# Two pre-norm residual graph layers: leaky-ReLU attention, then adjacency propagation

A Trainium2 kernel in Tile, and a series of changes to it. Each change is traced through the code, then its result is given.

For each of 32 batches the kernel normalises `x`, forms q and k scores on TensorE, and ranks the columns by q so that the leaky-ReLU softmax becomes prefix and suffix sums over sorted value rows. `scatter` writes the value rows to DRAM in rank order, `scan` and `sums` add them block by block with carry rows, and `gather`, `share` and `turn` bring each column's result back into `x`. A second normalisation and a matmul with the squared adjacency (`propagate`, `finish`) complete the batch. Every step has a time relative to `t0 = b * T`; the steps are sorted by time and then by insertion, so several batches are interleaved. Pools with a fixed number of slots per tag hold the tiles, and the framework derives every semaphore and slot wait from the tile accesses.

## The reference

~~~python
import numpy as np
import jax
import jax.numpy as jnp
def _softmax(x, axis=-1):
    return jax.nn.softmax(x, axis=axis)
def _gelu(x):
    return jax.nn.gelu(x, approximate=True)
def _silu(x):
    return jax.nn.silu(x)
def _sigmoid(x):
    return jax.nn.sigmoid(x)
def _layernorm(x, axis=-1, eps=1e-5):
    m = jnp.mean(x, axis=axis, keepdims=True)
    v = jnp.var(x, axis=axis, keepdims=True)
    return (x - m) / jnp.sqrt(v + eps)
def _scatter_add(tgt, idx, src, axis=0):
    return tgt.at[idx].add(src)
def _segment_sum(src, seg, n):
    return jax.ops.segment_sum(src, seg, n)
kernel_name = 'mk_adj_preln_d2_adj_1024_4aee23'
def setup_inputs(seed: int = 0):
    np.random.seed(seed)
    _w = jnp.asarray
    def _rec_inputs():
        import jax
        import jax.numpy as jnp
        _gk = jax.random.key(seed)
        x = -0.0003929 + 0.9999 * jax.random.normal(jax.random.fold_in(_gk, 1), (32, 512, 1024), jnp.float32)
        _a = jax.random.bernoulli(jax.random.fold_in(_gk, 2), 0.015625, (512, 512))
        _a = jnp.logical_or(_a, jnp.swapaxes(_a, -1, -2))
        _a = jnp.logical_or(_a, jnp.eye(512, dtype=bool))
        _af = _a.astype(jnp.float32)
        _af = _af * jax.random.uniform(jax.random.fold_in(_gk, 3), (512, 512), jnp.float32, 0.05, 0.198159)
        adj = _af
        return x, adj
    x, adj = _rec_inputs()
    def _L0_gnn_setup():
        import jax, jax.numpy as jnp
        import numpy as np
        NEG_SLOPE = 0.01
        key = jax.random.key(seed)
        k1, k2, k3, k4, k5 = jax.random.split(key, 5)
        B, C, N, O = (32, 512, 1024, 512)
        x = jax.random.normal(k1, (B, C, N), dtype=jnp.float32)
        wq = jax.random.normal(k2, (C,), dtype=jnp.float32) * (1.0 / np.sqrt(C))
        wk = jax.random.normal(k3, (C,), dtype=jnp.float32) * (1.0 / np.sqrt(C))
        wm = jax.random.normal(k4, (O, C), dtype=jnp.float32) * (1.0 / np.sqrt(C))
        bm = jax.random.normal(k5, (O,), dtype=jnp.float32) * 0.01
        return {'x': x, 'wq': wq, 'wk': wk, 'wm': wm, 'bm': bm}
    _L0_gnn_all = _L0_gnn_setup()
    _L0_gnn_in = {k: v for k, v in _L0_gnn_all.items() if k in ('wq', 'wk', 'bm', )}
    del _L0_gnn_all
    def _L1_gnn_setup():
        import jax, jax.numpy as jnp
        import numpy as np
        DIM = 199
        K_HOP = 3
        def _khop_support(n, k):
            A = np.eye(n, dtype=np.float64)
            idx = np.arange(n)
            A[idx, (idx + 1) % n] = 1.0
            A[(idx + 1) % n, idx] = 1.0
            S = np.linalg.matrix_power(A, k)
            return (S > 0).astype(np.float32)
        key = jax.random.key(seed)
        kx, kk = jax.random.split(key)
        batch, n, f = (256, DIM, 1024)
        x = jax.random.normal(kx, (batch, n, f), dtype=jnp.float32)
        support = jnp.asarray(_khop_support(n, K_HOP))
        limit = float(np.sqrt(6.0 / (n + n)))
        kernel = jax.random.uniform(kk, (n, n), minval=-limit, maxval=limit, dtype=jnp.float32)
        bias = jnp.zeros((f,), dtype=jnp.float32)
        return {'x': x, 'support': support, 'kernel': kernel, 'bias': bias}
    _L1_gnn_all = _L1_gnn_setup()
    _L1_gnn_in = {k: v for k, v in _L1_gnn_all.items() if k in ('bias', )}
    del _L1_gnn_all
    return {
        "x": x,
        "adj": adj,
        "L0_gnn_wq": _L0_gnn_in["wq"],
        "L0_gnn_wk": _L0_gnn_in["wk"],
        "L0_gnn_bm": _L0_gnn_in["bm"],
        "L1_gnn_bias": _L1_gnn_in["bias"],
    }
def reference(x, adj, L0_gnn_wq, L0_gnn_wk, L0_gnn_bm, L1_gnn_bias):
    import jax
    import jax.numpy as jnp
    def _L0_gnn_ref(x, wq, wk, wm, bm):
        import jax, jax.numpy as jnp
        import numpy as np
        NEG_SLOPE = 0.01
        q = jnp.einsum('c,bcn->bn', wq, x)
        k = jnp.einsum('c,bcn->bn', wk, x)
        scores = q[:, None, :] + k[:, :, None]
        scores = jnp.where(scores > 0, scores, NEG_SLOPE * scores)
        att = jax.nn.softmax(scores, axis=-1)
        agg = jnp.einsum('bcn,bmn->bcm', x, att)
        out = jnp.einsum('oc,bcm->bom', wm, agg) + bm[None, :, None]
        return jax.nn.relu(out)
    def _L1_gnn_ref(x, support, kernel, bias):
        import jax, jax.numpy as jnp
        import numpy as np
        DIM = 199
        K_HOP = 3
        def _khop_support(n, k):
            A = np.eye(n, dtype=np.float64)
            idx = np.arange(n)
            A[idx, (idx + 1) % n] = 1.0
            A[(idx + 1) % n, idx] = 1.0
            S = np.linalg.matrix_power(A, k)
            return (S > 0).astype(np.float32)
        W = support * kernel
        out = jnp.einsum('bnf,nm->bmf', x, W)
        out = out + bias
        return out
    h = jnp.maximum(_layernorm(x, axis=-1), 0.0)
    x = x + _L0_gnn_ref(h, L0_gnn_wq, L0_gnn_wk, adj, L0_gnn_bm)
    h = jnp.maximum(_layernorm(x, axis=-1), 0.0)
    x = x + _L1_gnn_ref(h, adj, adj, L1_gnn_bias)
    return x
~~~

## The kernel

This version passes the check below.

~~~python
from contextlib import ExitStack
import concourse.bass as bass
import concourse.tile as tile
from concourse import mybir
from concourse.bass import ts
from concourse.masks import make_identity, make_lower_triangular, make_upper_triangular
from concourse._compat import with_exitstack
F32 = mybir.dt.float32
BF16 = mybir.dt.bfloat16
U32 = mybir.dt.uint32
AF = mybir.ActivationFunctionType
ALU = mybir.AluOpType
AX = mybir.AxisListType
P = 128
HALF = 512
SLOPE = 0.01
EPS = 1e-5
DATA = 126
SPLIT = 31
ROUND = 12582912.0
FAR = -1.0e30
@with_exitstack
def kernel_body(
    ctx: ExitStack,
    tc: tile.TileContext,
    x: bass.AP,
    adj: bass.AP,
    wq: bass.AP,
    wk: bass.AP,
    bm: bass.AP,
    bias: bass.AP,
    out: bass.AP,
):
    nc = tc.nc
    B, C, N = x.shape
    NC = C // P
    NN = N // P
    NH = N // HALF
    NB = N // DATA + 1
    W = C + 1
    const = ctx.enter_context(tc.tile_pool(name="const", bufs=1))
    xp = ctx.enter_context(tc.tile_pool(name="xp", bufs=4 * NC))
    hp = ctx.enter_context(tc.tile_pool(name="hp", bufs=NC))
    vp = ctx.enter_context(tc.tile_pool(name="vp", bufs=5))
    vsp = ctx.enter_context(tc.tile_pool(name="vsp", bufs=1))
    tp = ctx.enter_context(tc.tile_pool(name="tp", bufs=3))
    gp = ctx.enter_context(tc.tile_pool(name="gp", bufs=2))
    rp = ctx.enter_context(tc.tile_pool(name="rp", bufs=4))
    wp = ctx.enter_context(tc.tile_pool(name="wp", bufs=1))
    sp = ctx.enter_context(tc.tile_pool(name="sp", bufs=2))
    dr = ctx.enter_context(tc.tile_pool(name="dr", bufs=1, space=bass.MemoryType.DRAM))
    ps = ctx.enter_context(tc.tile_pool(name="ps", bufs=2, space=bass.MemoryType.PSUM))
    ps_s = ctx.enter_context(tc.tile_pool(name="ps_s", bufs=1, space=bass.MemoryType.PSUM))
    adjn = gp.tile([P, NC, C], F32, tag="G", name="adjn")
    nc.sync.dma_start(adjn, adj.rearrange("(r p) c -> p r c", p=P))
    wqk = const.tile([P, NC, 2], F32, name="wqk")
    nc.scalar.dma_start(wqk[:, :, 0], wq.rearrange("(c p) -> p c", p=P))
    nc.scalar.dma_start(wqk[:, :, 1], wk.rearrange("(c p) -> p c", p=P))
    bm_sb = const.tile([P, NC], F32, name="bm_sb")
    nc.scalar.dma_start(bm_sb, bm.rearrange("(c p) -> p c", p=P))
    bias_sb = const.tile([P, N], F32, name="bias_sb")
    nc.scalar.dma_start(bias_sb, bias.partition_broadcast(P))
    ident = const.tile([P, P], F32, name="ident")
    make_identity(nc, ident)
    before = const.tile([P, P], F32, name="before")
    make_lower_triangular(nc, before, diag=False)
    mask_b = const.tile([P, P], F32, name="mask_b")
    make_upper_triangular(nc, mask_b, diag=False)
    nc.vector.memset(mask_b[:, 0:1], 1.0)
    mask_a = const.tile([P, P], F32, name="mask_a")
    make_lower_triangular(nc, mask_a, diag=True)
    nc.vector.memset(mask_a[:, 32:33], 1.0)
    ones = const.tile([P, P], F32, name="ones")
    nc.vector.memset(ones, 1.0)
    eps_sb = const.tile([P, 1], F32, name="eps_sb")
    nc.vector.memset(eps_sb, EPS)
    nbm = const.tile([P, NC], F32, name="nbm")
    nc.vector.tensor_scalar(nbm, bm_sb, -1.0, None, ALU.mult)
    vds = [dr.tile([NB * P, W], F32, name=f"vd_{i}") for i in range(2)]
    tds = [dr.tile([NB * P, 2 * W], F32, name=f"td_{i}") for i in range(2)]
    qds = [dr.tile([NN, P], F32, name=f"qd_{i}") for i in range(2)]
    pad = vp.tile([P, W], F32, tag="v", name="pad")
    nc.vector.memset(pad, 0.0)
    nc.vector.memset(pad[:, C : C + 1], FAR)
    for i in range(2):
        for h in range(NB):
            nc.sync.dma_start(vds[i][ts(h, P), :], pad)
    wmT = const.tile([P, NC, C], F32, name="wmT")
    for c in range(NC):
        pt = ps.tile([P, HALF], F32, tag="mm", name=f"pt_{c}")
        for o in range(NC):
            nc.tensor.transpose(pt[:, ts(o, P)], adjn[:, o, ts(c, P)], ident)
        nc.vector.tensor_copy(wmT[:, c, :], pt)
    wsq = const.tile([P, NC, C], F32, name="wsq")
    nc.gpsimd.tensor_tensor(wsq, adjn, adjn, ALU.mult)
    steps = []
    def at(t, f, *args):
        steps.append((t, len(steps), f, args))
    class Batch:
        pass
    def load(s):
        s.x = []
        for c in range(NC):
            t = xp.tile([P, N], F32, tag="x", name=f"x_{s.b}_{c}")
            nc.sync.dma_start(t, x[s.b, ts(c, P), :])
            s.x.append(t)
    def stats(s, layer, c):
        if c == 0:
            s.mv = sp.tile([P, NC, 2], F32, tag=f"mv{layer}", name=f"mv{layer}_{s.b}")
        st = sp.tile([P, NH, 6], F32, tag=f"st{layer}", name=f"st{layer}_{s.b}_{c}")
        for i in range(NH):
            nc.vector.bn_stats(st[:, i, :], s.x[c][:, ts(i, HALF)])
        nc.vector.bn_aggr(s.mv[:, c, :], st.rearrange("p i s -> p (i s)"))
    def norm(s, layer):
        std = sp.tile([P, NC], F32, tag=f"std{layer}", name=f"std{layer}_{s.b}")
        nc.scalar.activation(std, s.mv[:, :, 1], AF.Sqrt, bias=eps_sb)
        s.rstd = sp.tile([P, NC], F32, tag=f"rstd{layer}", name=f"rstd{layer}_{s.b}")
        nc.vector.reciprocal(s.rstd, std)
        s.nmr = sp.tile([P, NC], F32, tag=f"nmr{layer}", name=f"nmr{layer}_{s.b}")
        nc.vector.scalar_tensor_tensor(s.nmr, s.mv[:, :, 0], -1.0, s.rstd, ALU.mult, ALU.mult)
        s.h = []
    def relu(s, layer, c):
        h = hp.tile([P, N], F32, tag=f"h{layer}", name=f"h{layer}_{s.b}_{c}")
        nc.scalar.activation(
            h, s.x[c], AF.Relu, bias=s.nmr[:, c : c + 1], scale=s.rstd[:, c : c + 1]
        )
        s.h.append(h)
        if layer == 0:
            nc.gpsimd.tensor_scalar(
                s.x[c], s.x[c], bm_sb[:, c : c + 1], 1.0, ALU.add, ALU.mult
            )
        else:
            nc.gpsimd.tensor_tensor(s.x[c], s.x[c], bias_sb, ALU.add)
    def scores(s):
        pq = ps_s.tile([P, NN, 2], F32, tag="small", name=f"pq_{s.b}")
        for j in range(NN):
            for c in range(NC):
                nc.tensor.matmul(
                    pq[:, j, :], s.h[c][:, ts(j, P)], wqk[:, c, :],
                    start=(c == 0), stop=(c == NC - 1),
                )
        s.qk = sp.tile([P, 2, NN], F32, tag="qk", name=f"qk_{s.b}")
        nc.vector.tensor_copy(s.qk, pq.rearrange("p j t -> p t j"))
        pr = ps_s.tile([NN, P], F32, tag="small", name=f"pr_{s.b}")
        nc.tensor.transpose(pr, s.qk[:, 0, :], ident)
        qt = sp.tile([NN, P], F32, tag="qt", name=f"qt_{s.b}")
        nc.vector.tensor_copy(qt, pr)
        qd = qds[s.b % 2]
        nc.sync.dma_start(qd, qt)
        s.qrow = wp.tile([P, N], F32, tag="qrow", name=f"qrow_{s.b}")
        nc.sync.dma_start(s.qrow, qd.rearrange("j p -> (j p)").partition_broadcast(P))
    def factors(s):
        qmax = sp.tile([P, 1], F32, tag="qmax", name=f"qmax_{s.b}")
        nc.vector.tensor_reduce(qmax, s.qrow, AX.X, ALU.max)
        s.nq = sp.tile([P, 2], F32, tag="nq", name=f"nq_{s.b}")
        nc.vector.tensor_scalar(s.nq[:, 0:1], qmax, -1.0, None, ALU.mult)
        nc.vector.tensor_scalar(s.nq[:, 1:2], qmax, -SLOPE, None, ALU.mult)
        top = sp.tile([P, NN], F32, tag="top", name=f"top_{s.b}")
        nc.vector.tensor_scalar(top, s.qk[:, 1, :], qmax, 0.0, ALU.add, ALU.max)
        s.B = sp.tile([P, NN], F32, tag="B", name=f"B_{s.b}")
        nc.scalar.activation(s.B, top, AF.Exp, scale=SLOPE - 1.0)
        s.cnt = sp.tile([P, 3, NN], F32, tag="cnt", name=f"cnt_{s.b}")
        s.sgn = sp.tile([P, NN], F32, tag="sgn", name=f"sgn_{s.b}")
    def rank(s, j):
        qc = s.qk[:, 0, j : j + 1]
        junk = wp.tile([P, N], BF16, tag="junk", name=f"junk_{s.b}_{j}")
        first = 0.0
        if j:
            nc.vector.tensor_scalar(
                junk[:, 0 : j * P], s.qrow[:, 0 : j * P], qc, None, ALU.is_le, ALU.add,
                accum_out=s.cnt[:, 0, j : j + 1],
            )
            first = s.cnt[:, 0, j : j + 1]
        nc.vector.tensor_scalar(
            junk[:, j * P :], s.qrow[:, j * P :], qc, first, ALU.is_lt, ALU.add,
            accum_out=s.cnt[:, 1, j : j + 1],
        )
        nc.vector.scalar_tensor_tensor(
            junk[:, ts(j, P)], s.qrow[:, ts(j, P)], qc, before, ALU.is_equal, ALU.mult,
            accum_out=s.cnt[:, 2, j : j + 1],
        )
    def low(s, j):
        junk = wp.tile([P, N], BF16, tag="junk2", name=f"junk2_{s.b}_{j}")
        nc.scalar.activation(
            junk, s.qrow, AF.Sign, bias=s.qk[:, 1, j : j + 1], accum_out=s.sgn[:, j : j + 1]
        )
    def rows_of(rk, name, b):
        t = sp.tile([P, NN], F32, tag="it", name=f"it{name}_{b}")
        nc.vector.tensor_scalar(
            t, rk, 1.0 / DATA, 0.5 / DATA - 0.5, ALU.mult, ALU.add
        )
        nc.vector.tensor_scalar(t, t, ROUND, -ROUND, ALU.add, ALU.add)
        g = sp.tile([P, NN], F32, tag="ig", name=f"ig{name}_{b}")
        nc.vector.scalar_tensor_tensor(g, t, -float(DATA), rk, ALU.mult, ALU.add)
        nc.vector.tensor_scalar(g, g, SPLIT - 0.5, 1.0, ALU.is_gt, ALU.add)
        nc.vector.scalar_tensor_tensor(t, t, 2.0, rk, ALU.mult, ALU.add)
        idx = sp.tile([P, NN], U32, tag=f"idx{name}", name=f"idx{name}_{b}")
        nc.vector.tensor_tensor(idx, t, g, ALU.add)
        return idx
    def to_rows(s):
        rk = sp.tile([P, NN], F32, tag="rk", name=f"rk_{s.b}")
        nc.vector.tensor_tensor(rk, s.cnt[:, 1, :], s.cnt[:, 2, :], ALU.add)
        s.idx = rows_of(rk, "q", s.b)
    def from_rows(s):
        rk = sp.tile([P, NN], F32, tag="rk2", name=f"rk2_{s.b}")
        nc.vector.tensor_scalar(rk, s.sgn, -0.5, N / 2.0, ALU.mult, ALU.add)
        nc.vector.tensor_scalar(rk, rk, ROUND, -ROUND, ALU.add, ALU.add)
        s.idg = rows_of(rk, "r", s.b)
    def value(s, j):
        pv = ps.tile([P, HALF], F32, tag="mm", name=f"pv_{s.b}_{j}")
        for c in range(NC):
            nc.tensor.matmul(
                pv, s.h[c][:, ts(j, P)], wmT[:, c, :], start=(c == 0), stop=(c == NC - 1)
            )
        s.pv[j] = pv
    def spread(s, j):
        v = vp.tile([P, W], F32, tag="v", name=f"v_{s.b}_{j}")
        nc.gpsimd.tensor_copy(v[:, C:W], s.qk[:, 0, j : j + 1])
        nc.scalar.copy(v[:, 0:C], s.pv.pop(j))
        s.v[j] = v
    def scatter(s, j):
        nc.gpsimd.indirect_dma_start(
            vds[s.b % 2][:, :], bass.IndirectOffsetOnAxis(ap=s.idx[:, j : j + 1], axis=0),
            s.v.pop(j)[:, :], None,
        )
    def fetch(s):
        s.vs = vsp.tile([P, NB, W], F32, tag="vs", name=f"vs_{s.b}")
        for h in range(NB):
            g = h // 2 if h % 2 == 0 else NB - 1 - h // 2
            nc.sync.dma_start(s.vs[:, g, :], vds[s.b % 2][ts(g, P), :])
    def weights(s):
        s.w = sp.tile([P, 2, NB], F32, tag="w", name=f"w_{s.b}")
        nc.scalar.activation(s.w[:, 0, :], s.vs[:, :, C], AF.Exp, bias=s.nq[:, 0:1])
        nc.scalar.activation(
            s.w[:, 1, :], s.vs[:, :, C], AF.Exp, bias=s.nq[:, 1:2], scale=SLOPE
        )
        e = sp.tile([P, 2, NB], F32, tag="e", name=f"e_{s.b}")
        nc.vector.memset(e, 0.0)
        for h in range(NB - 2, -1, -1):
            nc.vector.tensor_tensor(
                e[:, 0, h : h + 1], e[:, 0, h + 1 : h + 2], s.w[:, 0, h + 1 : h + 2], ALU.add
            )
        for h in range(1, NB):
            nc.vector.tensor_tensor(
                e[:, 1, h : h + 1], e[:, 1, h - 1 : h], s.w[:, 1, h - 1 : h], ALU.add
            )
        pd = ps_s.tile([P, 2, NB], F32, tag="small", name=f"pd_{s.b}")
        for k, mask in enumerate((mask_a, mask_b)):
            nc.tensor.matmul(pd[:, k, :], mask, s.w[:, k, :], start=True, stop=False)
            nc.tensor.matmul(pd[:, k, :], ones, e[:, k, :], start=False, stop=True)
        s.den = sp.tile([P, 2, NB], F32, tag="den", name=f"den_{s.b}")
        nc.vector.tensor_copy(s.den, pd)
        nc.gpsimd.memset(s.vs[32:33, NB - 1, 0:C], 0.0)
        nc.gpsimd.memset(s.vs[0:1, 0, 0:C], 0.0)
    def stationary(s, i):
        s.sm[i] = []
        for k, (mask, h, row) in enumerate(((mask_a, NB - 1 - i, 32), (mask_b, i, 0))):
            m = sp.tile([P, P], F32, tag="sm", name=f"sm_{s.b}_{i}_{k}", bufs=6)
            nc.vector.tensor_scalar(
                m, mask, s.w[:, k, h : h + 1], ident[:, row : row + 1], ALU.mult, ALU.add
            )
            s.sm[i].append(m)
    def scan(s, i):
        s.pt[i] = []
        for k, h in enumerate((NB - 1 - i, i)):
            p = ps.tile([P, C], F32, tag="sc", name=f"sc_{s.b}_{i}_{k}", bufs=3)
            nc.tensor.matmul(p, s.sm[i][k], s.vs[:, h, 0:C], start=True, stop=True)
            s.pt[i].append(p)
        s.sm.pop(i)
    def sums(s, i):
        for k, h in enumerate((NB - 1 - i, i)):
            t = tp.tile([P, W], F32, tag="t", name=f"t_{s.b}_{i}_{k}")
            if k == 0:
                nc.vector.tensor_copy(t[:, 0:C], s.pt[i][k])
            else:
                nc.scalar.copy(t[:, 0:C], s.pt[i][k])
            if i < NB - 1:
                row, to = (32, h - 1) if k == 0 else (0, h + 1)
                nc.gpsimd.tensor_copy(s.vs[row : row + 1, to, 0:C], t[row : row + 1, 0:C])
            nc.gpsimd.tensor_copy(t[:, C:W], s.den[:, k, h : h + 1])
            nc.sync.dma_start(tds[s.b % 2][ts(h, P), k * W : (k + 1) * W], t)
        s.pt.pop(i)
    def gather(s, j):
        if j % 4 == 0:
            s.g[j // 4] = gp.tile([P, 4, 2 * W], F32, tag="G", name=f"g_{s.b}_{j // 4}")
        nc.gpsimd.indirect_dma_start(
            s.g[j // 4][:, j % 4, :], None,
            tds[s.b % 2][:, :], bass.IndirectOffsetOnAxis(ap=s.idg[:, j : j + 1], axis=0),
        )
    def share(s, i):
        g = s.g[i]
        bb = s.B[:, 4 * i : 4 * i + 4]
        den = sp.tile([P, 4], F32, tag="dn", name=f"dn_{s.b}_{i}")
        nc.vector.tensor_tensor(den, g[:, :, 2 * W - 1], bb, ALU.mult)
        nc.vector.tensor_tensor(den, den, g[:, :, W - 1], ALU.add)
        rd = sp.tile([P, 2, 4], F32, tag="rd", name=f"rd_{s.b}_{i}")
        nc.vector.reciprocal(rd[:, 0, :], den)
        nc.vector.tensor_tensor(rd[:, 1, :], rd[:, 0, :], bb, ALU.mult)
        s.r[i] = []
        for j in range(4):
            r = rp.tile([P, C], F32, tag="r", name=f"r_{s.b}_{i}_{j}")
            nc.scalar.mul(r, g[:, j, 0:C], rd[:, 0, j : j + 1])
            nc.vector.scalar_tensor_tensor(
                r, g[:, j, W : W + C], rd[:, 1, j : j + 1], r, ALU.mult, ALU.add
            )
            s.r[i].append(r)
    def turn(s, i, o):
        pt = ps.tile([P, HALF], F32, tag="tr", name=f"tr_{s.b}_{i}_{o}")
        for j in range(4):
            nc.tensor.transpose(pt[:, ts(j, P)], s.r[i][j][:, ts(o, P)], ident)
        xh = s.x[o][:, ts(i, HALF)]
        nc.vector.scalar_tensor_tensor(xh, pt, nbm[:, o : o + 1], xh, ALU.max, ALU.add)
    def propagate(s, c, i):
        pg = ps.tile([P, HALF], F32, tag="mm", name=f"pg_{s.b}_{c}_{i}")
        for r in range(NC):
            nc.tensor.matmul(
                pg, wsq[:, r, ts(c, P)], s.h[r][:, ts(i, HALF)],
                start=(r == 0), stop=(r == NC - 1),
            )
        s.pg[c, i] = pg
    def finish(s, c, i):
        xh = s.x[c][:, ts(i, HALF)]
        nc.vector.tensor_tensor(xh, xh, s.pg.pop((c, i)), ALU.add)
        if i == NH - 1:
            nc.sync.dma_start(out[s.b, ts(c, P), :], s.x[c])
    T = 76.0
    for b in range(B):
        s = Batch()
        s.b, s.pv, s.v, s.sm, s.pt, s.g, s.r, s.pg = b, {}, {}, {}, {}, {}, {}, {}
        t0 = b * T
        at(t0 - 65, load, s)
        for c in range(NC):
            at(t0 - 52 + 3 * c, stats, s, 0, c)
            at(t0 - 30 + 2 * c, relu, s, 0, c)
        at(t0 - 38, norm, s, 0)
        at(t0 - 17, scores, s)
        at(t0 - 8, factors, s)
        for j in range(NN):
            at(t0 - 7 + 2 * j, rank, s, j)
            at(t0 - 6 + 2 * j, low, s, j)
            at(t0 + 5 * j, value, s, j)
            at(t0 + 5 * j + 4.5, spread, s, j)
            at(t0 + max(5 * j + 5.5, 11 + j), scatter, s, j)
        at(t0 + 9, to_rows, s)
        at(t0 + 11, from_rows, s)
        at(t0 + 46, fetch, s)
        at(t0 + 66, weights, s)
        for i in range(NB):
            at(t0 + 70 + 4.5 * i, stationary, s, i)
            at(t0 + 76.1 + 4.5 * i, scan, s, i)
            at(t0 + 78.5 + 4.5 * i, sums, s, i)
        for j in range(NN):
            at(t0 + 118 + 1.5 * j, gather, s, j)
        for i in range(2):
            at(t0 + 126 + 7 * i, share, s, i)
            for o in range(NC):
                at(t0 + 132 + 7 * i + o, turn, s, i, o)
        for c in range(NC):
            at(t0 + 152 + 2 * c, stats, s, 1, c)
            at(t0 + 162 + 2 * c, relu, s, 1, c)
        at(t0 + 160, norm, s, 1)
        for c in range(NC):
            for i in range(NH):
                u = 2 * c + i
                at(t0 + 195 + 4.1 * u, propagate, s, c, i)
                at(t0 + 199 + 4.1 * u, finish, s, c, i)
    steps.sort(key=lambda e: e[:2])
    with tc.manual_schedule():
        for _, _, f, args in steps:
            f(*args)
_INS = ["x", "adj", "L0_gnn_wq", "L0_gnn_wk", "L0_gnn_bm", "L1_gnn_bias"]
def kernel(**inputs):
    import numpy as _np
    import concourse.bacc as _bacc
    import concourse.tile as _tile
    from concourse import mybir as _mybir
    from concourse.bass_utils import run_bass_kernel_spmd as _run
    nc = _bacc.Bacc("TRN2", target_bir_lowering=False, num_devices=1)
    arrays, args = {}, []
    for name in _INS:
        a = _np.ascontiguousarray(inputs[name])
        arrays[f"in_{name}_dram"] = a
        args.append(
            nc.dram_tensor(f"in_{name}_dram", a.shape, _mybir.dt.from_np(a.dtype), kind="ExternalInput").ap()
        )
    shape = inputs["x"].shape
    args.append(nc.dram_tensor("out_0_dram", shape, _mybir.dt.float32, kind="ExternalOutput").ap())
    with _tile.TileContext(nc) as tc:
        kernel_body(tc, *args)
    r = _run(nc, [arrays], core_ids=[0])
    return r.results[0]["out_0_dram"]
~~~

## The check

Each version is built for the chip and then run in the instruction-level simulator with its race detector on. The run must end, and the outputs must be finite and agree with the reference within bounds. A version can fail by a data race (a PSUM bank conflict among them), a semaphore race, a deadlock, NaN or inf, wrong values, a read of memory that it has not written, or a refusal by the build. The simulator fills memory that was never written with NaN and refuses most reads of bytes that still belong to an earlier tile. Tile gives a tile its slot at its first write; tiles of one tag take their slots in the order in which the code first writes them, while other ready work may be reordered; a deadlock over slots is found when the kernel is built.

## Change 1, to the kernel above

~~~diff
--- before.py
+++ after.py
@@ -157,7 +157,7 @@
         nc.vector.tensor_scalar(s.nq[:, 1:2], qmax, -SLOPE, None, ALU.mult)
         top = sp.tile([P, NN], F32, tag="top", name=f"top_{s.b}")
         nc.vector.tensor_scalar(top, s.qk[:, 1, :], qmax, 0.0, ALU.add, ALU.max)
-        s.B = sp.tile([P, NN], F32, tag="B", name=f"B_{s.b}")
+        s.B = sp.tile([P, NN], F32, tag="B", name=f"B_{s.b}", bufs=4)
         nc.scalar.activation(s.B, top, AF.Exp, scale=SLOPE - 1.0)
         s.cnt = sp.tile([P, 3, NN], F32, tag="cnt", name=f"cnt_{s.b}")
         s.sgn = sp.tile([P, NN], F32, tag="sgn", name=f"sgn_{s.b}")
@@ -194,7 +194,7 @@
         nc.vector.scalar_tensor_tensor(g, t, -float(DATA), rk, ALU.mult, ALU.add)
         nc.vector.tensor_scalar(g, g, SPLIT - 0.5, 1.0, ALU.is_gt, ALU.add)
         nc.vector.scalar_tensor_tensor(t, t, 2.0, rk, ALU.mult, ALU.add)
-        idx = sp.tile([P, NN], U32, tag=f"idx{name}", name=f"idx{name}_{b}")
+        idx = sp.tile([P, NN], U32, tag=f"idx{name}", name=f"idx{name}_{b}", bufs=3)
         nc.vector.tensor_tensor(idx, t, g, ALU.add)
         return idx
     def to_rows(s):
@@ -298,7 +298,7 @@
         nc.vector.tensor_tensor(rd[:, 1, :], rd[:, 0, :], bb, ALU.mult)
         s.r[i] = []
         for j in range(4):
-            r = rp.tile([P, C], F32, tag="r", name=f"r_{s.b}_{i}_{j}")
+            r = g[:, j, 0:C]
             nc.scalar.mul(r, g[:, j, 0:C], rd[:, 0, j : j + 1])
             nc.vector.scalar_tensor_tensor(
                 r, g[:, j, W : W + C], rd[:, 1, j : j + 1], r, ALU.mult, ALU.add
@@ -323,7 +323,7 @@
         nc.vector.tensor_tensor(xh, xh, s.pg.pop((c, i)), ALU.add)
         if i == NH - 1:
             nc.sync.dma_start(out[s.b, ts(c, P), :], s.x[c])
-    T = 76.0
+    T = 80.0
     for b in range(B):
         s = Batch()
         s.b, s.pv, s.v, s.sm, s.pt, s.g, s.r, s.pg = b, {}, {}, {}, {}, {}, {}, {}
~~~

The change has `share` write `r` into `g[:, j, 0:C]` instead of an `rp` tile, gives `s.B` four buffers and each `idx` tag three, and sets `T` to 80.0. Two things are to be checked: whether each `g` tile keeps every value that `share` and `turn` still need until its last read, and whether the two `mm` slots serve `value` and `propagate` in the new step order.

Each gathered row of `g` has 2 × 513 columns, and `r` covers columns 0 to 511. `share` reads denominators at columns 512 and 1025 and the second sums at 513 to 1024, which no write into `r` touches. `nc.scalar.mul` and the `scalar_tensor_tensor` read and write `r` at identical positions, ordered by the tracked dependence on those bytes. `turn` reads `r` last at t0+135 and t0+142. The next tiles in the two `G` slots are first written by batch b+1's `gather` at t0+198 and t0+204, so each `g` keeps its values.

In tag `mm` a tile finds a free slot at the latest once the readers of the tile two before it, and of all tiles ahead of that one, are done. Batch b's first `propagate` and batch b+2's `value` 7 both fall at t0+195, and insertion puts `propagate` first. They take the slots of `pv` 5 and 6, read by `spread` at t0+189.5 and t0+194.5. `propagate` 1 at t0+199.1 follows `finish` 0 at t0+199; `propagate` 2 at t0+203.2 follows `spread` 7 at t0+199.5. Each later `propagate` u follows `finish` u−2. Batch b+3's values begin at t0+240, after the last `finish` at t0+227.7. Every wait points backwards.

Verdict: it passes the check.

Result: the version passed the check.

## Change 2, to the kernel above

~~~diff
--- before.py
+++ after.py
@@ -120,7 +120,9 @@
         nc.vector.scalar_tensor_tensor(s.nmr, s.mv[:, :, 0], -1.0, s.rstd, ALU.mult, ALU.mult)
         s.h = []
     def relu(s, layer, c):
-        h = hp.tile([P, N], F32, tag=f"h{layer}", name=f"h{layer}_{s.b}_{c}")
+        h = hp.tile(
+            [P, N], F32, tag=f"h{layer}", name=f"h{layer}_{s.b}_{c}", bufs=NC + 1 - layer
+        )
         nc.scalar.activation(
             h, s.x[c], AF.Relu, bias=s.nmr[:, c : c + 1], scale=s.rstd[:, c : c + 1]
         )
~~~

The change gives the `h0` tag of `hp` `NC + 1` buffers and keeps the `h1` tag at `NC`. Two things are to be checked: whether all SBUF pools together fit in a partition's usable bytes with the added `h0` tile, and whether each `h0` slot is rewritten by `relu` only after the `scores` and `value` matmuls that read its earlier tile.

With each tile's row rounded up to 32 bytes, the pools opened before `sp` take these bytes per partition: `const` 23,168, `xp` 65,536, `vp` 10,400, `vsp` 18,496, `tp` 6,240, `gp` 32,832, `rp` 8,192 and `wp` 8,192. `hp` now holds five `h0` and four `h1` tiles of 4,096 bytes, 36,864. That is 209,920 in all. The Trainium skill's page "SBUF — State Buffer" gives 224 KiB per partition less 16 KiB of DMA-descriptor scratch, 212,992 bytes, so at most 3,072 remain. `sp`, the last SBUF pool, asks for 6,592: six `sm` tiles of 512 bytes and 3,520 bytes for its other tags at two buffers each. The total of 216,512 exceeds the partition's usable bytes by at least 3,520, so `sp` cannot be placed.

Batch b's `h0` tiles are last read by `value` 7 at t0+35, after `scores` at t0−17. Batch b+1's `relu` writes begin at t0+46, so the slot order itself holds. The kernel still cannot be built, because `sp` has no room.

Verdict: the build refuses it.

Result: the version was refused by the build.

~~~text
ValueError: Not enough space for pool "sp" with 6.4375 kb per partition, max_allocated=0 in MemoryType.SB. There was 2.84375 kb per partition left
  Pool allocated at kernel.py:50
  line 391, in kernel: kernel_body(tc, *args)
~~~

## Change 3, on top of change 1

~~~diff
--- before.py
+++ after.py
@@ -157,7 +157,7 @@
         nc.vector.tensor_scalar(s.nq[:, 1:2], qmax, -SLOPE, None, ALU.mult)
         top = sp.tile([P, NN], F32, tag="top", name=f"top_{s.b}")
         nc.vector.tensor_scalar(top, s.qk[:, 1, :], qmax, 0.0, ALU.add, ALU.max)
-        s.B = sp.tile([P, NN], F32, tag="B", name=f"B_{s.b}", bufs=4)
+        s.B = sp.tile([P, NN], F32, tag="B", name=f"B_{s.b}")
         nc.scalar.activation(s.B, top, AF.Exp, scale=SLOPE - 1.0)
         s.cnt = sp.tile([P, 3, NN], F32, tag="cnt", name=f"cnt_{s.b}")
         s.sgn = sp.tile([P, NN], F32, tag="sgn", name=f"sgn_{s.b}")
@@ -194,7 +194,7 @@
         nc.vector.scalar_tensor_tensor(g, t, -float(DATA), rk, ALU.mult, ALU.add)
         nc.vector.tensor_scalar(g, g, SPLIT - 0.5, 1.0, ALU.is_gt, ALU.add)
         nc.vector.scalar_tensor_tensor(t, t, 2.0, rk, ALU.mult, ALU.add)
-        idx = sp.tile([P, NN], U32, tag=f"idx{name}", name=f"idx{name}_{b}", bufs=3)
+        idx = sp.tile([P, NN], U32, tag=f"idx{name}", name=f"idx{name}_{b}")
         nc.vector.tensor_tensor(idx, t, g, ALU.add)
         return idx
     def to_rows(s):
~~~

The change returns `s.B` and the `idx` tiles to the two buffers that `sp` gives by default, with `T` at 80.0 and `r` still inside `g`. Two things are to be checked: whether `share` finishes reading `s.B` before `factors` two batches later needs its slot, and whether `gather` finishes reading `s.idg` before `from_rows` two batches later needs its slot.

Tag `B` has two slots, so batch b+2's tile takes batch b's. `factors` writes `s.B` with `nc.scalar.activation` at t0−8, and its only readers are the two `share` steps at t0+126 and t0+133, through `bb`. With `T` at 80.0, batch b+2's `factors` stands at t0+152, 19 units after the last read. `share` needs batch b's `g` and `s.B` and the small `dn` and `rd` tiles, and batch b+2's `factors` produces none of these. The slot wait therefore points backwards and ends.

`from_rows` makes `s.idg` in tag `idxr` at t0+11. The eight `gather` steps read it from t0+118 to t0+128.5, and a slot is released only after every accessor, the indirect DMAs included. Batch b+2's `from_rows` comes at t0+171. The `gather` DMAs wait for batch b's `sums` and for `G` slots last read by batch b−1, all earlier steps. Tag `idxq` is safe likewise: `scatter` 7 reads it at t0+40.5 and the next writer of that slot runs at t0+169.

Verdict: it passes the check.

Result: the version passed the check.

## Change 4, on top of change 1

~~~diff
--- before.py
+++ after.py
@@ -298,7 +298,7 @@
         nc.vector.tensor_tensor(rd[:, 1, :], rd[:, 0, :], bb, ALU.mult)
         s.r[i] = []
         for j in range(4):
-            r = g[:, j, 0:C]
+            r = rp.tile([P, C], F32, tag="r", name=f"r_{s.b}_{i}_{j}")
             nc.scalar.mul(r, g[:, j, 0:C], rd[:, 0, j : j + 1])
             nc.vector.scalar_tensor_tensor(
                 r, g[:, j, W : W + C], rd[:, 1, j : j + 1], r, ALU.mult, ALU.add
@@ -323,7 +323,7 @@
         nc.vector.tensor_tensor(xh, xh, s.pg.pop((c, i)), ALU.add)
         if i == NH - 1:
             nc.sync.dma_start(out[s.b, ts(c, P), :], s.x[c])
-    T = 80.0
+    T = 76.0
     for b in range(B):
         s = Batch()
         s.b, s.pv, s.v, s.sm, s.pt, s.g, s.r, s.pg = b, {}, {}, {}, {}, {}, {}, {}
~~~

The change gives `share` its own `rp` tiles for `r` again and sets `T` to 76.0, keeping four buffers for `s.B` and three for each `idx` tag. Two things are to be checked: whether the pools fit in an SBUF partition with `rp` and the extra `sp` buffers together, and whether the second `share` can obtain `r` slots without blocking the `turn` steps that release them.

With rows rounded up to 32 bytes, the pools before `sp` take 23,168 (`const`), 65,536 (`xp`), 32,768 (`hp`), 10,400 (`vp`), 18,496 (`vsp`), 6,240 (`tp`), 32,832 (`gp`), 8,192 (`rp`) and 8,192 (`wp`) bytes, together 205,824. `sp` takes 3,072 for `sm`, 128 for `B`, 96 for each `idx` tag and 3,328 for the rest, 6,720. The total is 212,544. The Trainium skill's page "SBUF — State Buffer" leaves 224 − 16 = 208 KiB, about 212,992 bytes, so the pools fit, though closely.

One `share` fills all four `rp` slots. The steps run `turn` (0,0) at t0+132, `turn` (0,1) and then, by insertion, the second `share` at t0+133, and `turn` (0,2) and (0,3) at t0+134 and t0+135. The second `share` waits for the transposes of those last two. They run on TensorE and need the first four `r` tiles, already written, and two `tr` slots. Those slots are freed by the VectorE reads of `turn` (0,0) and (0,1), both placed before the second `share`. Nothing they need waits on it, so the `r` slots come free.

Verdict: it passes the check.

Result: the version passed the check.
